# A change to a kernel

A Trainium2 kernel in raw Bass. Each change is traced through the code before it is run; then its result is given, and at the end why.

## The inputs

From the reference program:

~~~python
kernel_name = 'mk_flamingo_gated_d2_seqx_r4_b286a4'
~~~

The reference program's inputs, by name, type and shape:

~~~text
x: float32 [4, 1024, 256]
ctx_1024: float32 [4, 77, 256]
mask_BxS_ff1: float32 [4, 1024]
mask_BxS2_ik0: int32 [4, 77]
g_xattn: float32 [2]
g_ffn: float32 [2]
L0_xattn_Ws: float32 [256, 256]
L0_xattn_W: float32 [256, 256]
L0_xattn_w: float32 [256, 1]
L0_xattn_b: float32 [1, 256]
L0_xattn_Wcw: float32 [1, 256]
L0_xattn_bcw: float32 [1]
L0_xattn_Wcb: float32 [1, 256]
L0_xattn_bcb: float32 [1]
L0_ffn_W: float32 [256, 256]
L0_ffn_b: float32 [256]
L0_ffn_lora_down: float32 [4, 100]
L0_ffn_lora_up: float32 [50, 4]
L0_ffn_down_aux: float32 [100, 256]
L0_ffn_up_aux: float32 [256, 50]
L1_xattn_Wq: float32 [256, 256]
L1_xattn_bq: float32 [256]
L1_xattn_Wk: float32 [256, 256]
L1_xattn_bk: float32 [256]
L1_xattn_Wv: float32 [256, 256]
L1_xattn_bv: float32 [256]
L1_xattn_Wo: float32 [256, 256]
L1_xattn_bo: float32 [256]
L1_ffn_router_w: float32 [16, 256]
L1_ffn_bias: float32 [16]
L1_ffn_gate_w: float32 [16, 256, 256]
L1_ffn_up_w: float32 [16, 256, 256]
L1_ffn_down_w: float32 [16, 256, 256]
L1_ffn_sh_gate_w: float32 [256, 512]
L1_ffn_sh_up_w: float32 [256, 512]
L1_ffn_sh_down_w: float32 [512, 256]
~~~

## The kernel

This version passes the check below. Parts that the changes do not touch are left out, as marked.

~~~python
from contextlib import ExitStack
import numpy as np
import concourse.bass as bass
from concourse import mybir
F32 = mybir.dt.float32
F16 = mybir.dt.float16
I32 = mybir.dt.int32
ALU = mybir.AluOpType
ACT = mybir.ActivationFunctionType
AX = mybir.AxisListType.X
P = 128
D = 256
KC = D // P
B, S, TXT = 4, 1024, 77
TOK = 512
NT = TOK // P
STEPS = B * S // TOK
HALVES = S // TOK
HEADS, DH = 16, 16
HC = P // DH
PAIRS = HC * TXT
PH = PAIRS // 2
PCH = -(-PAIRS // P)
ROWS = [min(P, PAIRS - P * k) for k in range(PCH)]
GRP = -(-TXT // 4)
SL = 4 * GRP
E, NG, EPG, TOPG, TOPK = 16, 4, 4, 2, 4
EX = E + 2
NEG = -1e30
SCALE = 2.5
EPS = 1e-5
HRING = 8
SETS = 2 * GRP
SLOTS = 3 * EX
NORM1, NORM1T, FEAT = 0, 3, 5
PRELUDE = SLOTS - 1 - FEAT
SOFT, FILM, KV, KVN, X1, LN2, LN2T, LIN, LN3, LN3T, QPROJ, PEAK, PEAKT, SCORES, PV, OT, WO, LN4, LN4T, ROUTE = (
    1, 4, 7, 5, 8, 9, 12, 14, 15, 18, 20, 22, 30, (31, 36), (35, 41), 42, 44, 45, 48, 50)
PEAK_SLOTS = [PEAK + u for u in range(NT * KC)]
SCORE_SLOTS = [first + k // 2 for first in SCORES for k in range(PCH)]
BUSY = (LN2T, LN3T, QPROJ, SCORES[0], SCORES[0] + 1, SCORES[0] + 2, SCORES[1], SCORES[1] + 1, OT, LN4T,
        PRELUDE + NORM1T)
TANH_SLOTS = [i for i in range(1, SLOTS - 2) if i not in BUSY]
KV0 = 20
class Step:
    def __init__(self, const, r=None):
        self.const, self.r, self.half = const, r, const % HALVES
    def at(self, per, k):
        return self.const * per + k if self.r is None else self.r * (2 * per) + (self.const * per + k)
    def batch_at(self, per, k):
        return self.batch() * per + k if self.r is None else self.r * per + (self.const // 2 * per + k)
    def batch(self):
        return self.const // 2 if self.r is None else self.r + self.const // 2
    def index(self):
        return self.const if self.r is None else self.r * 2 + self.const
class Chain:
    def __init__(self, eng, sem):
        self.eng, self.sem, self.n, self.per, self.at = eng, sem, 0, None, None
    def begin(self, at):
        self.at, self.n = at, 0
    def end(self):
        assert self.per in (None, self.n)
        self.per = self.n
    def link(self, ins):
        ins.then_inc(self.sem, 1)
        self.n += 1
        self.eng.wait_ge(self.sem, self.at(self.per or 0, self.n))
def build(nc, a, out):
    ctx = ExitStack()
    with ctx:
        ctx.enter_context(nc.allow_non_contiguous_dma(reason="small vectors and matrices, once"))
        def sb(name, shape, dt=F32):
            return ctx.enter_context(nc.sbuf_tensor(name, shape, dt))
        def sem(name):
            return ctx.enter_context(nc.semaphore(name))
        gate_hi, gate_lo, up_hi, up_lo = (sb(n, [P, EX, KC, D], F16) for n in
                                          ("gate_hi", "gate_lo", "up_hi", "up_lo"))
        down_dram = nc.dram_tensor("down_split", [EX, P, 2 * KC * D], F16, kind="Internal").ap()
# ... lines 79 to 96 left out
        gains = sb("gains", [P, 4])
# ... lines 98 to 121 left out
        combine = sb("combine", [P, 2, NT, EX])
        tile3 = sb("tile3", [P, 3, TOK])
        hid_hi, hid_lo = sb("hid_hi", [P, 4, TOK], F16), sb("hid_lo", [P, 4, TOK], F16)
        region = sb("tanh_tiles", [P, HRING * TOK])
        tanh_tiles = region[:, :].rearrange("p (n t) -> p n t", n=HRING)
# ... lines 127 to 135 left out
        lora_dT = work[:, o0 + 100:o0 + 104]
        lora_uT = work[:, o0 + 104:o0 + 154]
        down_aux = work[:, o0 + 154:o0 + 410]
        lora1 = work[:, o0 + 410:o0 + 666]
        lora2 = work[:, o0 + 666:o0 + 922]
# ... lines 141 to 147 left out
        half = PCH * TOK // 2
# ... lines 149 to 153 left out
        rs = work[:, 2048:2048 + 11 * NT * E].rearrange("p (r t e) -> p r t e", r=11, t=NT)
# ... lines 155 to 160 left out
        RING = len(stage)
        down_tmp = [(hid_hi, hid_lo, n) for n in range(4)]
        psF = ctx.enter_context(nc.psum_tensor("psF", [P, 3, 512], F32))
        psG = ctx.enter_context(nc.psum_tensor("psG", [P, 2, 512], F32))
        psU = ctx.enter_context(nc.psum_tensor("psU", [P, 2, 512], F32))
        psY = ctx.enter_context(nc.psum_tensor("psY", [P, 2, D], F32))
        RHO = 2
# ... lines 168 to 177 left out
        setup_pe, setup_dve, setup_act, setup_chain, pool_chain = (
            sem(n) for n in ("setup_pe", "setup_dve", "setup_act", "setup_chain", "pool_chain"))
# ... lines 180 to 182 left out
        feat_ready = sem("feat_ready")
# ... lines 184 to 189 left out
        h_ready = sem("h_ready")
        rho_part = sem("rho_part")
# ... lines 192 to 197 left out
        peakT_ps, peakT_ready = sem("peakT_ps"), sem("peakT_ready")
        sc_ps, p_ready, p_hi_ready, p_lo_ready = (
            sem(n) for n in ("sc_ps", "p_ready", "p_hi_ready", "p_lo_ready"))
        pv_ps, o_ready = sem("pv_ps"), sem("o_ready")
        wo_ps = sem("wo_ps")
        logit_ps, score_ready = sem("logit_ps"), sem("score_ready")
        front_chain = sem("front_chain")
        gu_ps, tanh_done, v_done, g_done, ghi_done, glo_done = (
            sem(n) for n in ("gu_ps", "tanh_done", "v_done", "g_done", "ghi_done", "glo_done"))
        y_ps, y_used = sem("y_ps"), sem("y_used")
        down_loaded = [sem(f"down_loaded{n}") for n in range(3)]
        HID = 2 * EX
        xv = a["x"].rearrange("b (h t p) d -> (b h) p t d", h=HALVES, p=P)
        ov = out.rearrange("b (h t p) d -> (b h) p t d", h=HALVES, p=P)
        def w256(w):
            return w.rearrange("(k p) n -> p k n", p=P)
        def expert(e, what):
            if e < E:
                return w256(a[f"L1_ffn_{what}_w"][e])
            s = e - E
            if what == "down":
                return w256(a["L1_ffn_sh_down_w"][s * D:(s + 1) * D, :])
            return w256(a[f"L1_ffn_sh_{what}_w"][:, s * D:(s + 1) * D])
        staged = [(e, what) for e in range(EX) for what in ("gate", "up", "down")]
        def run(eng, prelude, slot):
            def side_by_side(sc, mi, ex):
                for i in range(SLOTS):
                    slot(i, sc, mi, ex)
                    if prelude and sc and i >= PRELUDE and not (sc.const == STEPS - 1 and sc.r is None):
                        prelude(i - PRELUDE, Step(sc.const + 1, sc.r))
            if prelude:
                for j in range(FEAT + 1):
                    prelude(j, Step(0))
            side_by_side(Step(0), None, None)
            side_by_side(Step(1), Step(0), None)
            side_by_side(Step(2), Step(1), Step(0))
            with eng.Fori(0, STEPS // 2 - 2) as r:
                side_by_side(Step(3, r), Step(2, r), Step(1, r))
                side_by_side(Step(4, r), Step(3, r), Step(2, r))
            side_by_side(Step(STEPS - 1), Step(STEPS - 2), Step(STEPS - 3))
            side_by_side(None, Step(STEPS - 1), Step(STEPS - 2))
            side_by_side(None, None, Step(STEPS - 1))
        def earlier(ex, e):
            if e >= 0:
                return ex, e
            return (Step(ex.const - 1, ex.r), e + EX) if ex.const else None
        def halves_at(ex, i):
            e, k = i // 3, i % 3
            if k == 0:
                return None
            due = earlier(ex, e - 3 + k)
            return (*due, 2 - k) if due else None
        last_halves = [(EX - 2, 1), (EX - 1, 0), (EX - 1, 1)]
        def kv_stage(i, sc, st):
            if st is None:
                return (sc, i - KV0) if sc and sc.const == 0 else (None, 0)
            return (st, i - KV) if st.half == 0 and st.const else (None, 0)
        def kv_parts(n):
            if n < 4:
                c, cut = n // 2, slice(n % 2 * PH, (n % 2 + 1) * PH)
                return K_lo[:, c, cut], K_hi[:, c, cut], kv32[:, n % 2, 0:PH]
            m, rows = n - 4, ROWS[n - 4]
            return (V_lo[0:rows, m], V_hi[0:rows, m, :, 0:P],
                    kv32[0:rows, n % 2, 0:D].rearrange("p (c d) -> p c d", c=KC))
        block = ctx.enter_context(nc.Block())
        @block.sync
        def _(sp):
            def load_x(st):
                if st.const:
                    sp.wait_ge(xn_ready, st.at(3, -2))
                sp.dma_start(xin[:, :, :], xv[st.index()]).then_inc(x_loaded, 16)
            def load_scan(st):
                if st.const:
                    sp.wait_ge(xn_scan, st.at(1, 0))
                sp.dma_start(xscan[:, :, :], xv[st.index()]).then_inc(xscan_loaded, 16)
            load_scan(Step(0))
            sp.dma_start(ctx_rows[0:TXT], a["ctx_1024"].rearrange("b t d -> t b d")).then_inc(text_loaded, 16)
# ... lines 275 to 286 left out
            sp.dma_start(up_rows, a["L0_ffn_up_aux"].rearrange("(c p) u -> p c u", p=P)).then_inc(lora_loaded, 16)
            sp.dma_start(lora_dT[0:100], a["L0_ffn_lora_down"].rearrange("r d -> d r")).then_inc(lora_loaded, 16)
            sp.dma_start(lora_uT[0:4], a["L0_ffn_lora_up"].rearrange("u r -> r u")).then_inc(lora_loaded, 16)
            sp.dma_start(down_aux[0:100], a["L0_ffn_down_aux"]).then_inc(lora_loaded, 16)
            sp.dma_start(rw_rows[0:E], a["L1_ffn_router_w"].rearrange("e (k p) -> e k p", k=KC)).then_inc(lora_loaded, 16)
# ... lines 292 to 312 left out
            def load_down(st, e):
                if e < 3:
                    if st.const:
                        sp.wait_ge(y_ps, st.at(HID, 2 * (e - 3) + 2))
                else:
                    sp.wait_ge(y_ps, st.at(HID, 2 * (e - 3) + 2))
                sp.dma_start(down[:, e % 3].rearrange("p a b c -> p (a b c)"), down_dram[e]).then_inc(down_loaded[e % 3], 16)
# ... lines 320 to 346 left out
        def _(pool):
# ... lines 348 to 376 left out
            pool.memset(peakT[:, :], 0.0).then_inc(consts, 1)
            def slot(i, sc, st, ex):
                if ex and i % 3 > 0:
                    q = 2 * (i // 3) + i % 3 - 1
                    pool.wait_ge(ghi_done, ex.at(HID, q + 1))
                    if q >= 4 or ex.const:
                        pool.wait_ge(y_ps, ex.at(HID, 2 * (q // 2) - 2))
                    pool.tensor_tensor(hid_lo[:, q % 4], tile3[:, q % 3], hid_hi[:, q % 4], ALU.subtract).then_inc(glo_done, 1)
                kst, k0 = kv_stage(i, sc, st)
                if kst and 0 <= k0 < KVN:
                    for n in range(2 * k0, min(2 * (k0 + 1), 9)):
                        pool.wait_ge(kv_hi, kst.batch_at(9, n + 1))
                        lo, hi, src = kv_parts(n)
                        pool.tensor_tensor(lo, src, hi, ALU.subtract).then_inc(kv_lo, 1)
                if st is None:
                    return
                for m in range(2 * PCH):
                    if i == SCORE_SLOTS[m]:
                        k, rows = m % PCH, ROWS[m % PCH]
                        pool.wait_ge(p_hi_ready, st.at(2 * PCH, m + 1))
                        pool.tensor_tensor(p_lo[0:rows, k], p32[0:rows, m % 2], p_hi[0:rows, k], ALU.subtract).then_inc(p_lo_ready, 1)
            run(pool, None, slot)
        @block.tensor
        def _(pe):
            def product(out_, terms):
                for n, (lh, ll, rh, rl) in enumerate(terms):
                    pe.matmul(out_, lh, rh, start=n == 0, stop=False)
                    pe.matmul(out_, lh, rl, start=False, stop=False)
                    last = pe.matmul(out_, ll, rh, start=False, stop=n == len(terms) - 1)
                return last
            def turn(out_, in_, rows=P):
                return pe.transpose(out_, in_, ident[0:rows, 0:rows])
            pe.wait_ge(consts, 1)
            pe.wait_ge(text_loaded, 64)
            for b in range(B):
                for k in range(KC):
                    last = turn(psG[:, k, b * TXT:(b + 1) * TXT], ctx_rows[0:TXT, b, k * P:(k + 1) * P], TXT)
            last.then_inc(setup_pe, 1)
            pe.wait_ge(setup_dve, 1)
            for c in range(KC):
                for k in range(KC):
                    last = pe.matmul(psU[:, c, 0:B * TXT], Ws[:, k, c * P:(c + 1) * P], ctxT[:, k, :],
                                     start=k == 0, stop=k == KC - 1)
            last.then_inc(setup_pe, 1)
            def setup_rest():
                pe.wait_ge(wc_loaded, 80)
                for n in range(2):
                    for k in range(KC):
                        last = pe.matmul(psG[:, n, 0:B * TXT], wc_cols[:, n, k:k + 1].to_broadcast([P, P]), ctxT[:, k, :],
                                         start=k == 0, stop=k == KC - 1)
                last.then_inc(setup_pe, 1)
                pe.wait_ge(lora_loaded, 80)
                for c in range(2):
                    pe.transpose(psY[0:50, 0, c * P:(c + 1) * P], up_rows[:, c, :], ident[:, :])
                for k in range(KC):
                    turn(psY[:, 1, 128 + k * E:128 + (k + 1) * E], rw_rows[0:E, k, :], E)
                pe.matmul(psF[0:4, 2, 0:D], lora_dT[0:100, :], down_aux[0:100, :], start=True, stop=True).then_inc(setup_pe, 1)
                pe.wait_ge(setup_dve, 4)
                pe.matmul(psF[0:50, 2, 0:D], lora_uT[0:4, 0:50], lora1[0:4, :], start=True, stop=True).then_inc(setup_pe, 1)
                pe.wait_ge(setup_dve, 5)
                pe.wait_ge(small_loaded[1], 16)
                wnat = small_stage[1].rearrange("p (o d) -> p o d", o=2)
                for k in range(KC):
                    pe.matmul(psU[:, k, 0:D], lora2[0:50, k * P:(k + 1) * P], up_auxT[0:50, :], start=True, stop=False)
                    for o in range(2):
                        last = pe.matmul(psU[:, k, o * P:(o + 1) * P], wnat[:, o, k * P:(k + 1) * P], ident[:, :],
                                         start=False, stop=o == 1)
                last.then_inc(setup_pe, 1)
            def gate_up(ex, q):
                e, f = q // 2, q % 2
                if q == 0:
                    pe.wait_ge(lo_ready, ex.at(8, 8))
                if ex.const == 0 and f == 0:
                    pe.wait_ge(split_done, 3 * e + 2)
                if q >= 2 or ex.const:
                    pe.wait_ge(g_done, ex.at(HID, q - 1))
                for ps, wh, wl in ((psG, gate_hi, gate_lo), (psU, up_hi, up_lo)):
                    last = product(ps[:, f], [(wh[:, e, k, f * P:(f + 1) * P], wl[:, e, k, f * P:(f + 1) * P],
                                               eT_hi[:, ex.half, k], eT_lo[:, ex.half, k]) for k in range(KC)])
                last.then_inc(gu_ps, 1)
            def down_half(ex, e, hf):
                if hf == 0:
                    pe.wait_ge(glo_done, ex.at(HID, 2 * e + 2))
                    pe.wait_ge(down_loaded[e % 3], ex.at(6 * 16, 16 * (e // 3 + 1)))
                if 2 * e + hf or ex.const:
                    pe.wait_ge(y_used, ex.at(HID, 2 * e + hf))
                for t in (2 * hf, 2 * hf + 1):
                    last = product(psY[:, t % 2], [(hid_hi[:, (2 * e + f) % 4, t * P:(t + 1) * P],
                                                    hid_lo[:, (2 * e + f) % 4, t * P:(t + 1) * P],
                                                    down[:, e % 3, 0, f], down[:, e % 3, 1, f]) for f in range(2)])
                last.then_inc(y_ps, 1)
            def transpose_x(done):
                for c in range(KC):
                    for t in range(NT):
                        last = turn(psF[:, c, t * P:(t + 1) * P], xn[:, t, c * P:(c + 1) * P])
                    last.then_inc(done, 1)
            def rho_set(st, g, c):
                js = range(min(4, TXT - 4 * g))
                pe.wait_ge(h_ready, st.at(2 * TXT, 8 * g + (c + 1) * len(js)))
                for j in js:
                    n = 8 * g + c * len(js) + j
                    last = pe.matmul(psF[32 * j:32 * j + 32, RHO, :], wslide[:, c, 31 - g:63 - g], tanh_tiles[:, n % HRING],
                                     start=g == 0 and c == 0, stop=c == 1 and 4 * (g + 1) + j >= TXT)
                last.then_inc(rho_part, 1)
            def prelude(j, st):
                if j == NORM1T:
                    pe.wait_ge(xn_scan, st.at(1, 1))
                    if st.const == 1:
                        pe.wait_ge(kv_hi, 9)
                    if st.const >= 2:
                        pe.wait_ge(score_ready, st.at(1, -1))
                    transpose_x(xT_scan)
                if j == FEAT:
                    if st.const == 0:
                        pe.wait_ge(setup_dve, 3)
                    pe.wait_ge(lo_scan, st.at(2, 2))
                    for c in range(KC):
                        last = product(psF[:, c], [(W0h[:, k, c * P:(c + 1) * P], W0l[:, k, c * P:(c + 1) * P],
                                                    xT_hi[:, k], xT_lo[:, k]) for k in range(KC)])
                    last.then_inc(feat_ps, 1)
            def scan(i, st):
                for s in range(SETS):
                    if i == TANH_SLOTS[s] + 1:
                        if s == 0:
                            if st.const == 0:
                                pe.wait_ge(consts, 2)
                            else:
                                pe.wait_ge(rhoT_ready, st.at(1, 0))
                        rho_set(st, s // 2, s % 2)
            def slot(i, sc, st, ex):
                if sc and sc.const == 0 and i == 0:
                    setup_rest()
                if ex:
                    k = i % 3
                    due = halves_at(ex, i)
                    if due:
                        down_half(*due)
                    if k < 2:
                        gate_up(ex, 2 * (i // 3) + k)
                if sc:
                    scan(i, sc)
                kst, k0 = kv_stage(i, sc, st)
                if kst and 0 <= k0 < KVN:
                    if k0 == 0:
                        pe.wait_ge(ctx8_ready, kst.batch_at(1, 1))
                        if kst.const:
                            pe.wait_ge(sm_sub, kst.at(1, 1))
                        else:
                            pe.wait_ge(feat_ready, 2)
                    flat_hi = ctx8_hi.rearrange("p k h t -> p k (h t)")
                    flat_lo = ctx8_lo.rearrange("p k h t -> p k (h t)")
# ... lines 528 to 544 left out
                if i == SOFT:
                    pe.wait_ge(rhoT_ready, st.at(1, 1))
                    if st.const < STEPS - 1:
                        pe.wait_ge(feat_ready, st.at(2, 4))
                    else:
                        pe.wait_ge(score_ready, st.at(1, 0))
# ... lines 551 to 594 left out
                for m in range(2 * PCH):
                    if i == SCORE_SLOTS[m]:
# ... lines 597 to 608 left out
                        pe.matmul(dst, head_sel[:, c].rearrange("p h t -> p (h t)")[:, cut], peakT[:, :],
                                  start=False, stop=True).then_inc(sc_ps, 1)
                if i in PV:
                    c = PV.index(i)
# ... lines 613 to 649 left out
        def _(act):
            def high_half(dst, ready, per, n, st, done):
                for c in range(KC):
                    act.wait_ge(ready, st.at(per, 2 * n + c + 1))
                    act.copy(dst[:, c], psF[:, c]).then_inc(done, 1)
            def prelude(j, st):
                if j == NORM1T:
                    high_half(xT_hi, xT_scan, 2, 0, st, hi_scan)
            def scan(i, st):
                for s in range(SETS):
                    if i == TANH_SLOTS[s]:
                        g, c = s // 2, s % 2
                        if s == 0:
                            act.wait_ge(feat_ready, st.at(2, 2))
                            if st.const == 0:
                                act.wait_ge(rows_loaded, 128)
                                act.activation(gains[:, :], gains[:, :], ACT.Tanh).then_inc(setup_act, 1)
                        js = range(min(4, TXT - 4 * g))
                        if s >= 2:
                            act.wait_ge(rho_part, st.at(SETS, s - 1))
                        for j in js:
                            n = 8 * g + c * len(js) + j
                            act.activation(tanh_tiles[:, n % HRING], feat[:, c], ACT.Tanh,
                                           bias=text_now[:, c, 4 * g + j:4 * g + j + 1]).then_inc(h_ready, 1)
            def slot(i, sc, st, ex):
                if sc:
                    scan(i, sc)
                if ex:
                    if i % 3 > 0:
                        q = 2 * (i // 3) + i % 3 - 1
                        act.wait_ge(g_done, ex.at(HID, q + 1))
                        if q >= 4 or ex.const:
                            act.wait_ge(y_ps, ex.at(HID, 2 * (q // 2) - 2))
                        else:
                            act.wait_ge(down_stored[q], 32 * len(range(q, EX, 4)))
                        act.copy(hid_hi[:, q % 4], tile3[:, q % 3]).then_inc(ghi_done, 1)
                    if i % 3 < 2:
                        q = 2 * (i // 3) + i % 3
                        act.wait_ge(gu_ps, ex.at(HID, q + 1))
                        if q >= 3 or ex.const:
                            act.wait_ge(glo_done, ex.at(HID, q - 2))
                        else:
                            act.wait_ge(split_done, len(staged))
                        act.activation(tile3[:, q % 3], psG[:, q % 2], ACT.Tanh, scale=0.5).then_inc(tanh_done, 1)
                if st is None:
                    return
                if i == SOFT + 1:
                    act.wait_ge(sm_sub, st.at(1, 1))
                    act.activation(sm[:, 2], sm[:, 1], ACT.Exp).then_inc(sm_exp, 1)
                if i == FILM:
                    act.wait_ge(film_in, st.at(1, 1))
                    for n in range(2):
                        last = act.activation(film[:, n], film[:, n], ACT.Tanh, bias=bc_row[:, n:n + 1])
                    last.then_inc(film_ready, 1)
                if i == LN2T:
                    high_half(xT_hi, xT_ps, 8, 0, st, hi_ready)
                if i == LN3T:
                    high_half(xT_hi, xT_ps, 8, 1, st, hi_ready)
                if i == QPROJ:
                    for c in range(KC):
                        act.wait_ge(q32_ready, st.at(2, c + 1))
                        act.copy(qT_hi[:, c], xn_t[:, c]).then_inc(q_hi, 1)
                if i == PEAKT:
                    act.wait_ge(peakT_ps, st.at(1, 1))
                    act.mul(peakT[0:32, :], psF[0:32, 0], -1.0).then_inc(peakT_ready, 1)
                for m in range(2 * PCH):
                    if i == SCORE_SLOTS[m]:
                        k, rows = m % PCH, ROWS[m % PCH]
                        act.wait_ge(sc_ps, st.at(2 * PCH, m + 1))
                        if m >= 2:
                            act.wait_ge(p_lo_ready, st.at(2 * PCH, m - 1))
                        act.activation(p32[0:rows, m % 2], psF[0:rows, k % 2], ACT.Exp).then_inc(p_ready, 1)
                if i == OT:
                    high_half(xT_hi, xT_ps, 8, 2, st, hi_ready)
                if i == LN4T:
                    if st.const >= 2:
                        act.wait_ge(gu_ps, st.at(HID, -HID))
                    high_half(eT_hi[:, st.half], xT_ps, 8, 3, st, hi_ready)
                if i == ROUTE:
                    act.wait_ge(logit_ps, st.at(1, 1))
                    act.activation(rs[:, 0], psF[:, 0, 0:NT * E].rearrange("p (t e) -> p t e", t=NT), ACT.Tanh,
                                   scale=0.5).then_inc(score_ready, 1)
            run(act, prelude, slot)
        @block.vector
        def _(dve):
            su = Chain(dve, setup_chain)
            su.begin(lambda per, k: k)
            fr = Chain(dve, front_chain)
            sn = Chain(dve, scan_chain)
            kv = Chain(dve, kv_chain)
            def split(ch, hi, lo, src):
                ch.link(dve.tensor_copy(hi, src))
                return dve.tensor_tensor(lo, src, hi, ALU.subtract)
            su.link(dve.memset(coef_w[:, :, :], 0.0))
            su.link(dve.memset(coef_b[:, :, :], 0.0))
            su.link(dve.memset(text_mask[:, :, :], -3e38))
            def setup_text():
                dve.wait_ge(setup_pe, 1)
                su.link(dve.tensor_copy(ctxT, psG[:, :, 0:B * TXT]))
                split(su, ctxT_hi[:, :, :], ctxT_lo[:, :, :], ctxT).then_inc(setup_dve, 1)
                dve.wait_ge(setup_pe, 2)
                dve.wait_ge(text_loaded, 64)
                for c in range(KC):
                    last = dve.tensor_scalar(text_bias[:, c, :], psU[:, c, 0:B * TXT], bcol[:, c:c + 1], None, ALU.add)
                last.then_inc(setup_dve, 1)
                dve.wait_ge(small_loaded[0], 16)
                split(su, W0h[:, :, :], W0l[:, :, :], small_stage[0].rearrange("p (k d) -> p k d", k=KC)).then_inc(setup_dve, 1)
            def setup_rest():
                def by_slot(dst, src, op):
                    whole = TXT // 4
                    d = dst.rearrange("p (j i) -> p i j", j=4)
                    op(d[:, 0:whole, :], src[:, 0:4 * whole].rearrange("p (i j) -> p i j", j=4))
                    su.link(op(d[:, whole, 0:TXT - 4 * whole], src[:, 4 * whole:TXT]))
                dve.wait_ge(setup_pe, 3)
                dve.wait_ge(wc_loaded, 80)
                for b in range(B):
                    for n, dst in enumerate((coef_w, coef_b)):
                        by_slot(dst[:, b], psG[:, n, b * TXT:(b + 1) * TXT], lambda d, s: dve.tensor_copy(d, s))
                    by_slot(text_mask[:, b], mask_int[:, b],
                            lambda d, s: dve.tensor_scalar(d, s, 1.0, -NEG, ALU.subtract, ALU.mult))
                dve.wait_ge(setup_pe, 4)
                dve.tensor_copy(up_auxT[0:50, :], psY[0:50, 0, :])
                split(su, RWh[:, :, :], RWl[:, :, :], psY[:, 1, 128:128 + KC * E].rearrange("p (k e) -> p k e", k=KC))
                dve.tensor_copy(lora1[0:4, :], psF[0:4, 2, 0:D]).then_inc(setup_dve, 1)
                dve.wait_ge(setup_pe, 5)
                dve.tensor_copy(lora2[0:50, :], psF[0:50, 2, 0:D]).then_inc(setup_dve, 1)
                for n, (hi, lo) in ((2, (Wkh, Wkl)), (3, (Wvh, Wvl)), (4, (Wqh, Wql)), (5, (Woh, Wol))):
                    dve.wait_ge(small_loaded[n], 16)
                    split(su, hi[:, :, :], lo[:, :, :], small_stage[n].rearrange("p (k d) -> p k d", k=KC))
                dve.wait_ge(setup_pe, 6)
                split(su, W1h[:, :, :], W1l[:, :, :], psU[:, :, 0:D]).then_inc(setup_dve, 1)
                dve.wait_ge(setup_act, 1)
                dve.wait_ge(rows_loaded, 128)
                dve.tensor_scalar(b1_row[:, :], b1_row[:, :], gains[:, 2:3], None, ALU.mult)
                dve.tensor_scalar(bo_row[:, :], bo_row[:, :], gains[:, 1:2], None, ALU.mult)
                dve.tensor_scalar(bq[:, :], bq[:, :], float(DH) ** -0.5, None, ALU.mult)
                su.link(dve.memset(combine[:, :, :, E:EX], 0.5))
                su.link(dve.tensor_scalar(combine[:, :, :, E:EX], combine[:, :, :, E:EX], gains[:, 3:4], None, ALU.mult))
                dve.wait_ge(consts, 9)
            def split_expert(n):
                e, what = staged[n]
                dve.wait_ge(stage_loaded[n % RING], 16 * (n // RING + 1))
                if what == "down":
                    if e >= 4:
                        dve.wait_ge(down_stored[e % 4], 32 * (e // 4))
                    hi, lo, src = hid_hi[:, e % 4], hid_lo[:, e % 4], stage[n % RING]
                else:
                    hi, lo = (gate_hi, gate_lo) if what == "gate" else (up_hi, up_lo)
                    hi, lo, src = hi[:, e], lo[:, e], stage[n % RING].rearrange("p (k d) -> p k d", k=KC)
                split(su, hi, lo, src).then_inc(split_done, 1)
# ... lines 800 to 812 left out
            def inverse_root(ch, rstd):
                ch.link(dve.tensor_scalar(rstd.bitcast(I32), veps[:, :].bitcast(I32), -0.5, 1597463007.0,
                                          ALU.mult, ALU.add))
                for _ in range(3):
                    ch.link(dve.tensor_tensor(nwt[:, :], rstd, rstd, ALU.mult))
                    ch.link(dve.scalar_tensor_tensor(out=nwt[:, :], in0=nwt[:, :], scalar=-0.5, in1=veps[:, :],
                                                     op0=ALU.mult, op1=ALU.mult))
                    ch.link(dve.scalar_tensor_tensor(out=rstd, in0=nwt[:, :], scalar=1.5, in1=rstd,
                                                     op0=ALU.add, op1=ALU.mult))
            def normalise(ch, src, norm, done):
                inverse_root(ch, norm[:, 1])
                for t in range(NT):
                    last = dve.tensor_scalar(xn[:, t, :], src[:, t, :], norm[:, 0, t:t + 1], norm[:, 1, t:t + 1],
                                             ALU.subtract, ALU.mult)
                last.then_inc(done, 1)
            def low_half(hi, lo, ready, per, n, st, done):
                for c in range(KC):
                    dve.wait_ge(ready, st.at(per, 2 * n + c + 1))
                    dve.tensor_tensor(lo[:, c], psF[:, c], hi[:, c], ALU.subtract).then_inc(done, 1)
            def compare(v, n, a_, b_):
                mine = v.unsqueeze(3).to_broadcast([P, NT, n, n])
                theirs = v.unsqueeze(2).to_broadcast([P, NT, n, n])
                low = lower[:, 0:n, 0:n].unsqueeze(1).to_broadcast([P, NT, n, n])
                dve.tensor_tensor(a_, theirs, mine, ALU.is_gt)
                fr.link(dve.tensor_tensor(b_, theirs, mine, ALU.is_equal))
                fr.link(dve.tensor_tensor(b_, b_, low, ALU.mult))
            def count(dst, a_, b_):
                fr.link(dve.tensor_tensor(a_, a_, b_, ALU.add))
                fr.link(dve.tensor_reduce(dst, a_, AX, ALU.add))
            def route(part, st):
                score, biased = rs[:, 1], rs[:, 2]
                by = biased.rearrange("p t (g n) -> p t g n", g=NG)
                if part == 0:
                    dve.wait_ge(score_ready, st.at(1, 1))
                    fr.link(dve.tensor_scalar(score, rs[:, 0], 0.5, 0.5, ALU.mult, ALU.add))
                    fr.link(dve.tensor_tensor(biased, score, rbias[:, :].unsqueeze(1).to_broadcast([P, NT, E]), ALU.add))
                    group_part(by)
                if part == 1:
                    compare(rs[:, 6], E, rank_a, rank_b)
                if part == 2:
                    count(rs[:, 7], rank_a, rank_b)
                if part == 3:
                    choose(st, score)
            def group_part(by):
                q4 = [rs[:, 3, :, 4 * n:4 * n + 4] for n in range(4)]
                dve.tensor_tensor(q4[0], by[:, :, :, 0], by[:, :, :, 1], ALU.max)
                dve.tensor_tensor(q4[1], by[:, :, :, 0], by[:, :, :, 1], ALU.min)
                dve.tensor_tensor(q4[2], by[:, :, :, 2], by[:, :, :, 3], ALU.max)
                fr.link(dve.tensor_tensor(q4[3], by[:, :, :, 2], by[:, :, :, 3], ALU.min))
                top, mid, rest_, second = [rs[:, 4, :, 4 * n:4 * n + 4] for n in range(4)]
                dve.tensor_tensor(top, q4[0], q4[2], ALU.max)
                dve.tensor_tensor(mid, q4[0], q4[2], ALU.min)
                fr.link(dve.tensor_tensor(rest_, q4[1], q4[3], ALU.max))
                fr.link(dve.tensor_tensor(second, mid, rest_, ALU.max))
                gscore, grank, chosen, off = [rs[:, 5, :, 4 * n:4 * n + 4] for n in range(4)]
                fr.link(dve.tensor_tensor(gscore, top, second, ALU.add))
                a4, b4 = (work[:, n:n + NT * NG * NG].rearrange("p (t e f) -> p t e f", t=NT, e=NG) for n in (0, 1024))
                compare(gscore, NG, a4, b4)
                count(grank, a4, b4)
                fr.link(dve.tensor_scalar(chosen, grank, float(TOPG), None, ALU.is_lt))
                fr.link(dve.tensor_scalar(off, chosen, 1.0, None, ALU.subtract))
                masked = rs[:, 6].rearrange("p t (g n) -> p t g n", g=NG)
                fr.link(dve.tensor_tensor(masked, by, chosen.unsqueeze(3).to_broadcast([P, NT, NG, EPG]), ALU.mult))
                fr.link(dve.tensor_tensor(masked, masked, off.unsqueeze(3).to_broadcast([P, NT, NG, EPG]), ALU.add))
            def choose(st, score):
                fr.link(dve.tensor_scalar(rs[:, 8], rs[:, 7], float(TOPK), None, ALU.is_lt))
                fr.link(dve.tensor_tensor(rs[:, 9], rs[:, 8], score, ALU.mult))
                total, scale = rs[:, 10, :, 0], rs[:, 10, :, 1]
                fr.link(dve.tensor_reduce(total, rs[:, 9], AX, ALU.add))
                fr.link(dve.tensor_scalar(total, total, 1e-20, None, ALU.add))
                fr.link(dve.reciprocal(scale, total))
                fr.link(dve.tensor_scalar(scale, scale, 0.5 * SCALE, gains[:, 3:4], ALU.mult, ALU.mult))
                fr.link(dve.tensor_tensor(combine[:, st.half, :, 0:E], rs[:, 9],
                                          scale.unsqueeze(2).to_broadcast([P, NT, E]), ALU.mult))
            def add_y(ex, e, hf):
                dve.wait_ge(y_ps, ex.at(HID, 2 * e + hf + 1))
                if e:
                    dve.wait_ge(y_used, ex.at(HID, 2 * (e - 1) + hf + 1))
                for t in (2 * hf, 2 * hf + 1):
                    xt = x[:, ex.half, t]
                    last = dve.scalar_tensor_tensor(out=xt, in0=psY[:, t % 2], scalar=combine[:, ex.half, t, e:e + 1],
                                                    in1=xt, op0=ALU.mult, op1=ALU.add)
                last.then_inc(y_used, 1)
            def prelude(j, st):
                if j == NORM1:
                    sn.begin(st.at)
                    dve.wait_ge(xscan_loaded, st.at(16, 16))
                    moments(sn, xscan, scan_norm[:, st.half])
                if j == NORM1 + 1:
                    normalise(sn, xscan, scan_norm[:, st.half], xn_scan)
                    if st.const == 0:
                        setup_text()
                if j == NORM1T:
                    low_half(xT_hi, xT_lo, hi_scan, 2, 0, st, lo_scan)
                if j == FEAT:
                    if st.const:
                        dve.wait_ge(h_ready, st.at(2 * TXT, 0))
                    dve.wait_ge(feat_ps, st.at(1, 1))
                    dve.tensor_copy(feat[:, :, :], psF[:, 0:KC]).then_inc(feat_ready, 1)
                    dve.tensor_copy(text_now[:, :, :], text_bias[:, :, bass.ds(st.batch() * TXT, TXT)]).then_inc(feat_ready, 1)
                    sn.end()
            def scan(i, st):
                if st.const == 0:
                    if i == 0:
                        setup_rest()
                    for n in range(len(staged) * i // (SLOTS - 3), min(len(staged) * (i + 1) // (SLOTS - 3), len(staged))):
                        split_expert(n)
            def slot(i, sc, st, ex):
                if ex:
# ... lines 922 to 925 left out
                    if k < 2:
                        q = 2 * e + k
                        dve.wait_ge(tanh_done, ex.at(HID, q + 1))
                        dve.scalar_tensor_tensor(out=tile3[:, q % 3], in0=tile3[:, q % 3], scalar=1.0, in1=psG[:, k],
                                                 op0=ALU.add, op1=ALU.mult).then_inc(v_done, 1)
                        dve.wait_ge(v_done, ex.at(HID, q + 1))
                        dve.tensor_tensor(tile3[:, q % 3], tile3[:, q % 3], psU[:, k], ALU.mult).then_inc(g_done, 1)
                if st and i == 0:
                    fr.begin(st.at)
                    dve.wait_ge(rho_part, st.at(SETS, SETS))
                    dve.tensor_copy(rhoT, psF[:, RHO]).then_inc(rhoT_ready, 1)
                if sc:
                    scan(i, sc)
                kst, k0 = kv_stage(i, sc, st)
                if kst and k0 == -2:
                    kv.begin(kst.batch_at)
                    t0 = kst.batch() * TXT
                    for dst, src in ((ctx8_hi, ctxT_hi), (ctx8_lo, ctxT_lo)):
                        for k2 in range(KC):
                            s = src[:, k2, bass.ds(t0, TXT)].unsqueeze(1).to_broadcast([P, HC, TXT])
# ... lines 946 to 1022 left out
                if i == QPROJ:
                    for c in range(KC):
                        dve.wait_ge(q_ps, st.at(2, c + 1))
                        dve.tensor_scalar(xn_t[:, c], psF[:, c], float(DH) ** -0.5, bq[:, c:c + 1], ALU.mult,
                                          ALU.add).then_inc(q32_ready, 1)
                    for c in range(KC):
                        dve.wait_ge(q_hi, st.at(2, c + 1))
# ... lines 1030 to 1058 left out
                        xj = xs[:, 2 * j:2 * j + 2].rearrange("p t d -> p (t d)")
                        last = dve.scalar_tensor_tensor(out=xj, in0=psF[:, j], scalar=gains[:, 1:2], in1=xj,
                                                        op0=ALU.mult, op1=ALU.add)
                    fr.link(last)
                if i == LN4T:
                    low_half(eT_hi[:, st.half], eT_lo[:, st.half], hi_ready, 8, 3, st, lo_ready)
                if ROUTE <= i < SLOTS:
                    route(i - ROUTE, st)
                if i == SLOTS - 1:
                    fr.end()
            run(dve, prelude, slot)
            for e, hf in last_halves:
                add_y(Step(STEPS - 1), e, hf)
INPUTS = ["x", "ctx_1024", "mask_BxS2_ik0", "g_xattn", "g_ffn",
# ... lines 1073 to 1078 left out
def kernel(**inputs):
# ... lines 1080 to 1083 left out
    for name in INPUTS:
        v = np.ascontiguousarray(inputs[name])
        arrays[f"in_{name}"] = v
        args[name] = nc.dram_tensor(f"in_{name}", v.shape, mybir.dt.from_np(v.dtype), kind="ExternalInput").ap()
    out = nc.dram_tensor("out_x", (B, S, D), F32, kind="ExternalOutput").ap()
# ... lines 1089 to 1092 left out
~~~

## The check

Each version is built for the chip and then run in the instruction-level simulator with its race detector on. The run must end, and the outputs must be finite and agree with the reference within bounds. A version can fail by a data race, a semaphore race, a deadlock, NaN or inf, wrong values, a read of memory that it has not written, or a refusal by the build. The simulator fills memory that was never written with NaN and refuses most reads of bytes that still belong to an earlier tile.

## Change 1, to the kernel above

~~~diff
--- before.py
+++ after.py
@@ -32,15 +32,18 @@
 HRING = 8
 SETS = 2 * GRP
 SLOTS = 3 * EX
-NORM1, NORM1T, FEAT = 0, 3, 5
-PRELUDE = SLOTS - 1 - FEAT
 SOFT, FILM, KV, KVN, X1, LN2, LN2T, LIN, LN3, LN3T, QPROJ, PEAK, PEAKT, SCORES, PV, OT, WO, LN4, LN4T, ROUTE = (
     1, 4, 7, 5, 8, 9, 12, 14, 15, 18, 20, 22, 30, (31, 36), (35, 41), 42, 44, 45, 48, 50)
 PEAK_SLOTS = [PEAK + u for u in range(NT * KC)]
 SCORE_SLOTS = [first + k // 2 for first in SCORES for k in range(PCH)]
-BUSY = (LN2T, LN3T, QPROJ, SCORES[0], SCORES[0] + 1, SCORES[0] + 2, SCORES[1], SCORES[1] + 1, OT, LN4T,
-        PRELUDE + NORM1T)
-TANH_SLOTS = [i for i in range(1, SLOTS - 2) if i not in BUSY]
+ROUTE_SLOTS = [ROUTE, ROUTE + 2, ROUTE + 3]
+NORM1, NORM1T, FEAT, COPY = 0, 3, 5, 6
+PRELUDE = [48, 49, 51, 53, 53]
+PRELUDE0 = [42, 43, 45, 47, 53]
+PHASES = [NORM1, NORM1 + 1, NORM1T, FEAT, COPY]
+BUSY = (LN2T, LN3T, QPROJ, SCORES[0], SCORES[0] + 1, SCORES[0] + 2, SCORES[1], SCORES[1] + 1, OT, LN4T, PRELUDE[2])
+BUSY1 = (2, 5, LN2T, PEAK, PEAK + 2, PEAK + 4, PEAK + 6, SCORES[0], SCORES[0] + 1, SCORES[0] + 2, SCORES[1] + 1)
+TANH_SLOTS, TANH_SLOTS1 = ([i for i in range(1, SLOTS - 2) if i not in busy][:SETS] for busy in (BUSY, BUSY1))
 KV0 = 20
 class Step:
     def __init__(self, const, r=None):
@@ -53,6 +56,13 @@
         return self.const // 2 if self.r is None else self.r + self.const // 2
     def index(self):
         return self.const if self.r is None else self.r * 2 + self.const
+def tanh_slots(st):
+    return TANH_SLOTS1 if st.const == 1 and st.r is None else TANH_SLOTS
+def preludes(i, sc):
+    if sc is None or (sc.const == STEPS - 1 and sc.r is None):
+        return []
+    slots = PRELUDE if sc.const or sc.r is not None else PRELUDE0
+    return [(phase, Step(sc.const + 1, sc.r)) for phase, at in zip(PHASES, slots) if at == i]
 class Chain:
     def __init__(self, eng, sem):
         self.eng, self.sem, self.n, self.per, self.at = eng, sem, 0, None, None
@@ -201,7 +211,7 @@
         pv_ps, o_ready = sem("pv_ps"), sem("o_ready")
         wo_ps = sem("wo_ps")
         logit_ps, score_ready = sem("logit_ps"), sem("score_ready")
-        front_chain = sem("front_chain")
+        front_chain, route_chain = sem("front_chain"), sem("route_chain")
         gu_ps, tanh_done, v_done, g_done, ghi_done, glo_done = (
             sem(n) for n in ("gu_ps", "tanh_done", "v_done", "g_done", "ghi_done", "glo_done"))
         y_ps, y_used = sem("y_ps"), sem("y_used")
@@ -223,11 +233,9 @@
             def side_by_side(sc, mi, ex):
                 for i in range(SLOTS):
                     slot(i, sc, mi, ex)
-                    if prelude and sc and i >= PRELUDE and not (sc.const == STEPS - 1 and sc.r is None):
-                        prelude(i - PRELUDE, Step(sc.const + 1, sc.r))
             if prelude:
-                for j in range(FEAT + 1):
-                    prelude(j, Step(0))
+                for phase in PHASES:
+                    prelude(phase, Step(0))
             side_by_side(Step(0), None, None)
             side_by_side(Step(1), Step(0), None)
             side_by_side(Step(2), Step(1), Step(0))
@@ -426,13 +434,14 @@
                                          start=k == 0, stop=k == KC - 1)
                 last.then_inc(setup_pe, 1)
                 pe.wait_ge(lora_loaded, 80)
+                pe.wait_ge(feat_ready, 2)
                 for c in range(2):
                     pe.transpose(psY[0:50, 0, c * P:(c + 1) * P], up_rows[:, c, :], ident[:, :])
                 for k in range(KC):
                     turn(psY[:, 1, 128 + k * E:128 + (k + 1) * E], rw_rows[0:E, k, :], E)
-                pe.matmul(psF[0:4, 2, 0:D], lora_dT[0:100, :], down_aux[0:100, :], start=True, stop=True).then_inc(setup_pe, 1)
+                pe.matmul(psF[0:4, 0, 0:D], lora_dT[0:100, :], down_aux[0:100, :], start=True, stop=True).then_inc(setup_pe, 1)
                 pe.wait_ge(setup_dve, 4)
-                pe.matmul(psF[0:50, 2, 0:D], lora_uT[0:4, 0:50], lora1[0:4, :], start=True, stop=True).then_inc(setup_pe, 1)
+                pe.matmul(psF[0:50, 0, 0:D], lora_uT[0:4, 0:50], lora1[0:4, :], start=True, stop=True).then_inc(setup_pe, 1)
                 pe.wait_ge(setup_dve, 5)
                 pe.wait_ge(small_loaded[1], 16)
                 wnat = small_stage[1].rearrange("p (o d) -> p o d", o=2)
@@ -496,7 +505,7 @@
                     last.then_inc(feat_ps, 1)
             def scan(i, st):
                 for s in range(SETS):
-                    if i == TANH_SLOTS[s] + 1:
+                    if i == tanh_slots(st)[s] + 1:
                         if s == 0:
                             if st.const == 0:
                                 pe.wait_ge(consts, 2)
@@ -504,8 +513,6 @@
                                 pe.wait_ge(rhoT_ready, st.at(1, 0))
                         rho_set(st, s // 2, s % 2)
             def slot(i, sc, st, ex):
-                if sc and sc.const == 0 and i == 0:
-                    setup_rest()
                 if ex:
                     k = i % 3
                     due = halves_at(ex, i)
@@ -515,6 +522,10 @@
                         gate_up(ex, 2 * (i // 3) + k)
                 if sc:
                     scan(i, sc)
+                for phase, nx in preludes(i, sc):
+                    prelude(phase, nx)
+                if sc and sc.const == 0 and i == 3:
+                    setup_rest()
                 kst, k0 = kv_stage(i, sc, st)
                 if kst and 0 <= k0 < KVN:
                     if k0 == 0:
@@ -657,10 +668,12 @@
                     high_half(xT_hi, xT_scan, 2, 0, st, hi_scan)
             def scan(i, st):
                 for s in range(SETS):
-                    if i == TANH_SLOTS[s]:
+                    if i == tanh_slots(st)[s]:
                         g, c = s // 2, s % 2
                         if s == 0:
                             act.wait_ge(feat_ready, st.at(2, 2))
+                            if st.const:
+                                act.wait_ge(rho_part, st.at(SETS, 0))
                             if st.const == 0:
                                 act.wait_ge(rows_loaded, 128)
                                 act.activation(gains[:, :], gains[:, :], ACT.Tanh).then_inc(setup_act, 1)
@@ -691,6 +704,8 @@
                         else:
                             act.wait_ge(split_done, len(staged))
                         act.activation(tile3[:, q % 3], psG[:, q % 2], ACT.Tanh, scale=0.5).then_inc(tanh_done, 1)
+                for phase, nx in preludes(i, sc):
+                    prelude(phase, nx)
                 if st is None:
                     return
                 if i == SOFT + 1:
@@ -735,6 +750,7 @@
             su = Chain(dve, setup_chain)
             su.begin(lambda per, k: k)
             fr = Chain(dve, front_chain)
+            rc = Chain(dve, route_chain)
             sn = Chain(dve, scan_chain)
             kv = Chain(dve, kv_chain)
             def split(ch, hi, lo, src):
@@ -770,9 +786,9 @@
                 dve.wait_ge(setup_pe, 4)
                 dve.tensor_copy(up_auxT[0:50, :], psY[0:50, 0, :])
                 split(su, RWh[:, :, :], RWl[:, :, :], psY[:, 1, 128:128 + KC * E].rearrange("p (k e) -> p k e", k=KC))
-                dve.tensor_copy(lora1[0:4, :], psF[0:4, 2, 0:D]).then_inc(setup_dve, 1)
+                dve.tensor_copy(lora1[0:4, :], psF[0:4, 0, 0:D]).then_inc(setup_dve, 1)
                 dve.wait_ge(setup_pe, 5)
-                dve.tensor_copy(lora2[0:50, :], psF[0:50, 2, 0:D]).then_inc(setup_dve, 1)
+                dve.tensor_copy(lora2[0:50, :], psF[0:50, 0, 0:D]).then_inc(setup_dve, 1)
                 for n, (hi, lo) in ((2, (Wkh, Wkl)), (3, (Wvh, Wvl)), (4, (Wqh, Wql)), (5, (Woh, Wol))):
                     dve.wait_ge(small_loaded[n], 16)
                     split(su, hi[:, :, :], lo[:, :, :], small_stage[n].rearrange("p (k d) -> p k d", k=KC))
@@ -851,8 +867,6 @@
                     compare(rs[:, 6], E, rank_a, rank_b)
                 if part == 2:
                     count(rs[:, 7], rank_a, rank_b)
-                if part == 3:
-                    choose(st, score)
             def group_part(by):
                 q4 = [rs[:, 3, :, 4 * n:4 * n + 4] for n in range(4)]
                 dve.tensor_tensor(q4[0], by[:, :, :, 0], by[:, :, :, 1], ALU.max)
@@ -874,16 +888,19 @@
                 masked = rs[:, 6].rearrange("p t (g n) -> p t g n", g=NG)
                 fr.link(dve.tensor_tensor(masked, by, chosen.unsqueeze(3).to_broadcast([P, NT, NG, EPG]), ALU.mult))
                 fr.link(dve.tensor_tensor(masked, masked, off.unsqueeze(3).to_broadcast([P, NT, NG, EPG]), ALU.add))
-            def choose(st, score):
-                fr.link(dve.tensor_scalar(rs[:, 8], rs[:, 7], float(TOPK), None, ALU.is_lt))
-                fr.link(dve.tensor_tensor(rs[:, 9], rs[:, 8], score, ALU.mult))
+            def choose(st):
+                rc.begin(st.at)
+                score = rs[:, 1]
+                rc.link(dve.tensor_scalar(rs[:, 8], rs[:, 7], float(TOPK), None, ALU.is_lt))
+                rc.link(dve.tensor_tensor(rs[:, 9], rs[:, 8], score, ALU.mult))
                 total, scale = rs[:, 10, :, 0], rs[:, 10, :, 1]
-                fr.link(dve.tensor_reduce(total, rs[:, 9], AX, ALU.add))
-                fr.link(dve.tensor_scalar(total, total, 1e-20, None, ALU.add))
-                fr.link(dve.reciprocal(scale, total))
-                fr.link(dve.tensor_scalar(scale, scale, 0.5 * SCALE, gains[:, 3:4], ALU.mult, ALU.mult))
-                fr.link(dve.tensor_tensor(combine[:, st.half, :, 0:E], rs[:, 9],
+                rc.link(dve.tensor_reduce(total, rs[:, 9], AX, ALU.add))
+                rc.link(dve.tensor_scalar(total, total, 1e-20, None, ALU.add))
+                rc.link(dve.reciprocal(scale, total))
+                rc.link(dve.tensor_scalar(scale, scale, 0.5 * SCALE, gains[:, 3:4], ALU.mult, ALU.mult))
+                rc.link(dve.tensor_tensor(combine[:, st.half, :, 0:E], rs[:, 9],
                                           scale.unsqueeze(2).to_broadcast([P, NT, E]), ALU.mult))
+                rc.end()
             def add_y(ex, e, hf):
                 dve.wait_ge(y_ps, ex.at(HID, 2 * e + hf + 1))
                 if e:
@@ -904,7 +921,7 @@
                         setup_text()
                 if j == NORM1T:
                     low_half(xT_hi, xT_lo, hi_scan, 2, 0, st, lo_scan)
-                if j == FEAT:
+                if j == COPY:
                     if st.const:
                         dve.wait_ge(h_ready, st.at(2 * TXT, 0))
                     dve.wait_ge(feat_ps, st.at(1, 1))
@@ -930,12 +947,16 @@
                                                  op0=ALU.add, op1=ALU.mult).then_inc(v_done, 1)
                         dve.wait_ge(v_done, ex.at(HID, q + 1))
                         dve.tensor_tensor(tile3[:, q % 3], tile3[:, q % 3], psU[:, k], ALU.mult).then_inc(g_done, 1)
+                if ex and i == 0:
+                    choose(ex)
                 if st and i == 0:
                     fr.begin(st.at)
                     dve.wait_ge(rho_part, st.at(SETS, SETS))
                     dve.tensor_copy(rhoT, psF[:, RHO]).then_inc(rhoT_ready, 1)
                 if sc:
                     scan(i, sc)
+                for phase, nx in preludes(i, sc):
+                    prelude(phase, nx)
                 kst, k0 = kv_stage(i, sc, st)
                 if kst and k0 == -2:
                     kv.begin(kst.batch_at)
@@ -1062,8 +1083,8 @@
                     fr.link(last)
                 if i == LN4T:
                     low_half(eT_hi[:, st.half], eT_lo[:, st.half], hi_ready, 8, 3, st, lo_ready)
-                if ROUTE <= i < SLOTS:
-                    route(i - ROUTE, st)
+                if i in ROUTE_SLOTS:
+                    route(ROUTE_SLOTS.index(i), st)
                 if i == SLOTS - 1:
                     fr.end()
             run(dve, prelude, slot)
~~~

### Trace

1. The diff, in order.
 - Constants: `PRELUDE` becomes a list `[48, 49, 51, 53, 53]`, step 0 uses `PRELUDE0`, and `COPY`, `ROUTE_SLOTS` and `BUSY1` are added.
 - Helpers `tanh_slots` and `preludes`.
 - Semaphore `route_chain`.
 - `run` loses its per-slot prelude call.
 - PE: `setup_rest` moves from the start of slot 0 to slot 3, waits `feat_ready` 2, and uses psF bank 0 instead of 2. Preludes are called inside the slot.
 - ACT: step-dependent tanh slots, and a wait on `rho_part` at s == 0.
 - DVE: lora copies from psF bank 0, `choose` at slot 0 of the expert stage on its own chain, the feature copy under `COPY`, and routing at 50, 52 and 53.

2. Slot counts. SLOTS is 54, GRP is 20, SETS is 40. `range(1, 52)` has 51 members. `BUSY` names 12, 18, 20, 31, 32, 33, 36, 37, 42, 48, 51, which is 11, so 40 remain and the last is 50. `BUSY1` names 2, 5, 12, 22, 24, 26, 28, 31, 32, 33, 37, also 11, so 40 remain and the last is 51. The last `rho_set` of step 1 is at 52. Indexing by s up to 39 is in range on both engines, and both call `tanh_slots(st)` with the same step.

3. Prelude timing for steps above 0. Old slots were 48+0, +1, +3, +5, which are 48, 49, 51, 53. The new list gives the same, but each phase now precedes the middle stage's work in its slot. At 48 the DVE runs moments on xscan before the `LN4T` low half. At 49 `normalise` writes xn. The previous xn readers are the PE transposes of slot 48, and the low half of slot 48 waited `hi_ready`, which follows `xT_ps`. At 51 PE waits `score_ready` at n for the next step n+1, met by ACT's slot 50 read of bank 0. Slot 53 has only the DVE's `count` beside it. The order is kept, as far as the printed slots show.

4. Prelude in step 0. Slots 42, 43, 45, 47, and the copy at 53. Does anything overwrite psF banks 0 and 1 between FEAT at 47 and the copy at 53? There is no middle stage, KV work runs at slots 20 to 24, and rho uses bank 2. PE's transposes at 45 wait `kv_hi` 9. The copy waits `h_ready` 154, whose last tanh is at ACT slot 50, so feat and text_now are not overwritten early. In step 1, PE's slot 1 waits `feat_ready` `st.at(2, 4)` = 4 before reusing psF.

5. Does FEAT moving before the last rho sets break the tanh ring? Sets 38 and 39 of step 0 write n = 152, 153, ring tiles 0 and 1. Step 1's set 0 writes tiles 0 to 3. Formerly `feat_ready` implied those rho matmuls were done, because FEAT followed them on PE. With FEAT at 47 that implication is gone for step 1. The new `act.wait_ge(rho_part, st.at(SETS, 0))` asks for 40. It covers set 1 (tiles 4 to 7) as well. Set 2 waits 41, the first set. PE reaches 40 by slot 51 of step 0 without needing ACT's step 1, so this wait cannot close a cycle.

6. PE setup at slot 3. PE slots 2 and 3 run rho sets 0 and 1. They need `consts` 2, `h_ready` 4 and 8. ACT gives these after `feat_ready` 2, `rows_loaded` and the gains tanh, none of which needs the DVE's setup_rest. DVE sits in setup_rest at slot 0 on `setup_pe` 3. PE then raises 3 and 4 on loads and `feat_ready` 2, which DVE raised in the Step(0) prelude. DVE answers with `setup_dve` 4 and 5. No cycle.

7. Bank 0 in setup. Before: feature values of step 0, read by the DVE copy. `pe.wait_ge(feat_ready, 2)` follows that copy. The matmul to `psF[0:4, 0, 0:D]` is read under `setup_pe` 4, overwritten after `setup_dve` 4, read again under 5, and PE waits `setup_dve` 5 before going on. Bank 2 now has an open rho group, started at set 0. Had the lora matmuls with start stayed there they would have cleared its bits, since the Trainium skill says a first matmul clears the whole 2 KiB bank over its quadrants. In bank 0 they do not touch it. Both operands remain PSUM reads by VectorE and PE writes, legal. psG and psU were last read before `setup_dve` 3, which PE waited on in FEAT.

8. Could delayed setup collide with tanh_tiles? ACT's sets 0 and 1 already filled all eight tiles without waiting for setup, so no new overlap arises.

9. `choose`. It has seven links on `route_chain`. For Step(0) `per` is None, so the waits are 1 to 7. Afterwards per is 7, and Step(1) waits 8 to 14. In the loop `Step(1, r)` gives 14r+7+k, and `Step(2, r)` gives 14r+14+k. The last is Step(7), at the last `side_by_side`. Every step 0 to 7 gets one. `fr` loses seven links uniformly, so its assertion holds.

10. Data of `choose`. `rs[:, 7]` is written at slot 53 through a linked reduce with a wait; `rs[:, 1]` at slot 50. The read is at slot 0 of the next pass, before the middle stage begins. ACT's next `rs[:, 0]` write is at slot 50 and is not read by choose. The combine half: step n's choose writes half n%2, whose last reader, add_y of n−2, is due early in the previous pass. add_y of n−1 early in this pass reads the other half. add_y of n, expert 0, comes after slot 0. The DVE lines of add_y placement are partly left out, but `halves_at` returns None for i = 0 and gives expert 0 first at slot 5.

11. Other users of work columns near 2048: pool and ACT score tiles may alias them, at slots 31 and later, behind `q32_ready`, which DVE raises after choose. The allocation lines are left out; the printed waits order such use.

12. `run` no longer calls preludes slot by slot. PE, ACT and DVE call `preludes(i, sc)`, before ACT's `if st is None: return`. The function returns nothing for Step(7) or None. Pool passes None. SP calls `load_scan(Step(0))` directly, which does not suggest a prelude there.

13. DVE at slot 42 of step 0 waits `xscan_loaded` 32 with 54·43//51 = 45 splits done, against 51 formerly at slot 48. Would SP issue `load_scan(Step(1))` only after loads that need more than 45 splits? That place and the list whose length is RING are left out. The load itself needs only `xn_scan` 1, met before slot 0. Likewise the aliases of `stage` are hidden: tile3 looks like one, by ACT's wait on `split_done`, and the earlier prelude touches xn, scan_norm, xT and psF instead. Nothing printed shows a fault.

14. sn chain: begin at NORM1 and end at COPY, with the same links in each step. scan_norm's half 1 is written in step 0 with no middle reader. This closes.

15. Weighing. The riskiest new access is ACT's first tanh of step 1 over tiles still read by rho, closed by the added `rho_part` wait. Next is bank 0 in setup, closed by `feat_ready` 2. The leftover risk is the unseen SP order in step 0, which could only give a deadlock. The forecast is a pass.

Verdict before the run: it passes the check (chance of passing: 79 in 100).

### Result

The version passed the check.

## Why change 1 passed

A near version failed with a data race:

~~~text
RaceCondition: Single-core race (core 0)
WRITE(tanh_tiles) without proper synchronization with prior op READ(tanh_tiles) which is PE instruction #275, but this WRITE is only synchronized with PE instructions through #274.
Prior Instruction I-2004 :  PE Matmult wait:S[h_ready]>=153 out=[dt.float32@psF_set+1024:[[1536, 32], [1, 512]]] in=[dt.float32@tanh_tiles_set:[[4096, 128], [1, 512]], dt.float32@wslide_set+12:[[126, 128], [1, 32]]] start_tensor_calc=False stop_tensor_calc=False tile_size=(128, 32) tile_position=(0, 0)  update:S[rho_part]++1
[cut]
~~~

From that version to this one:

~~~diff
--- before.py
+++ after.py
@@ -673,4 +673,6 @@
                         if s == 0:
                             act.wait_ge(feat_ready, st.at(2, 2))
+                            if st.const:
+                                act.wait_ge(rho_part, st.at(SETS, 0))
                             if st.const == 0:
                                 act.wait_ge(rows_loaded, 128)
~~~

The weakest place is the tanh ring between step 0 and step 1. `PRELUDE0` moves the FEAT product of step 1 to slot 47 of step 0, while rho sets 38 and 39 run at slots 50 and 51. Before the change FEAT ran at slot 53, after both sets on PE, so `act.wait_ge(feat_ready, st.at(2, 2))` also implied that those reads had finished. The added `act.wait_ge(rho_part, st.at(SETS, 0))` asks for 40 and restores that for step 1.

The near version lacks only this line and its `if st.const:`. Its message names a PE Matmult that waits `S[h_ready]>=153` and raises `rho_part`. From `8 * g + (c + 1) * len(js)` with g = 19, c = 0 and one j, 153 is set 38, which reads tile 152 % 8 = 0. The printed part of the message does not show the writing instruction. It is likely ACT's first tanh of step 1, n = 0, also tile 0. The rule comes from the code and the message: a ring tile that one engine reads and another rewrites may be rewritten only after a wait that implies its last reader completed. Within a step the wait `st.at(SETS, s - 1)` starts at `s >= 2`. Set 0 of step 1 therefore depends on the new line for tiles 0 and 1. Tiles 4 to 7 of set 1 were last read by set 37, which the wait for 38 at s = 39 of step 0 already covers.

The trace in hindsight. The forecast was right. Step 5 decided it: it found that FEAT at 47 removes the old implication, named tiles 0 and 1, and closed the risk with the wait for 40. The near run confirms that this hazard is real without the line. Recounted and standing: 40 tanh slots in each list, seven links in `choose`, 45 and 51 splits. Steps 11 and 13 rested on left-out lines: the aliases of `work` and `stage`, and the SP load order. The pass settles the doubt of step 13 about a deadlock in step 0, and the checker found no race for the aliases of step 11. It settles nothing about the chip.

To carry over. When a product is moved earlier on one engine, list the reads that its completion semaphore used to cover by queue order. For a ring reused across steps, check that the first writes of the next step wait for the last reads of the previous one.
